# A change to a kernel

A Trainium2 kernel in raw Bass. Each change is traced through the code before it is run; then its result is given, and at the end why.

## The inputs

From the reference program:

~~~python
kernel_name = 'mk_prb_d1_jaxref_r8_866db7'
~~~

The reference program's inputs, by name, type and shape:

~~~text
L0_attn_x: float32 [8, 512, 128]
L0_attn_w_qkv: float32 [128, 3072]
L0_attn_w_out: float32 [1024, 128]
L0_attn_b_out: float32 [128]
L0_attn_logit_scale: float32 [16, 1, 1]
L0_ffn_Wqkv: float32 [6, 128, 3072]
L0_ffn_q_scale: float32 [6, 64]
L0_ffn_k_scale: float32 [6, 64]
L0_ffn_Wo: float32 [6, 1024, 128]
L0_ffn_ln_g: float32 [6, 128]
L0_ffn_ln_b: float32 [6, 128]
L0_ffn_W1: float32 [6, 128, 682]
L0_ffn_b1: float32 [6, 682]
L0_ffn_W2: float32 [6, 341, 128]
L0_ffn_b2: float32 [6, 128]
~~~

## The kernel

This version passes the check below. Parts that the changes do not touch are left out, as marked.

~~~python
from contextlib import ExitStack
import numpy as np
import concourse.bass as bass
from concourse import mybir
P = 128
ALU = mybir.AluOpType
ACT = mybir.ActivationFunctionType
F32 = mybir.dt.float32
I32 = mybir.dt.int32
BF16 = mybir.dt.bfloat16
X = mybir.AxisListType.X
DIM = 128
H, DH = 16, 64
PAIRS = H // 2
INNER = H * DH
WIN = 32
KEYS = 2 * WIN
SEQ = 512
NU = SEQ // P
NW = P // WIN
QK_SCALE = 8.0
MAX_LOG_SCALE = float(np.log(1.0 / 0.01))
NORM_FLOOR = 1e-24
EPS = 1e-5
FH = int(DIM * 4 * 2 / 3)
CH = [P, P, FH - 2 * P]
NC = len(CH)
ONES_ROW = 96
NEG = -1e30
RS = 11
RS_POOL = 12
TILES = H * NU
def build(nc, x_in, consts, a_logit, a_bout, a_wqk, a_wv, a_wo, l_wqk, l_wv, l_wo, l_scale, l_w1, l_w2, l_small, out):
    NB = x_in.shape[0]
    L = l_w1.shape[0]
    NBLK = NB * NU
    x_dram = x_in.rearrange("b (k p) d -> p (b k) d", p=P)
    out_dram = out.rearrange("b (k p) d -> b p k d", p=P)
    with ExitStack() as ctx:
        def sb(name, shape, dt=F32):
            return ctx.enter_context(nc.sbuf_tensor(name, shape, dt))
        credits = {}
        def sem(name, credit=0):
            s = ctx.enter_context(nc.semaphore(name))
            credits[name] = (s, credit)
            return s
        def at(name, n):
            return n + credits[name][1]
# ... lines 49 to 51 left out
        xsT = sb("xsT", [P, WIN + SEQ + 1])
        xdup = sb("xdup", [P, NW, 2, KEYS])
        xw = sb("xw", [P, NU, NW, DIM])
        qk = sb("qk", [P, 2 * INNER])
        sq = sb("sq", [P, 2 * INNER])
        t12 = sb("t12", [P, 4 * INNER])
# ... lines 58 to 74 left out
        onesd = sb("onesd", [P, P])
        ss = sb("ss", [P, 2 * H])
        c15 = sb("c15", [P, 2 * H])
        rn = sb("rn", [P, 2 * H])
        rt = sb("rt", [P, 2 * H])
# ... lines 80 to 84 left out
        st = sb("st", [P, NU, 6])
        agg = sb("agg", [P, NU, 2])
# ... lines 87 to 94 left out
        anm = sb("anm", [P, 4])
        aden = sb("aden", [P, 4])
        ardn = sb("ardn", [P, 4])
        w1 = sb("w1", [P, 2 * FH])
        w1s = sb("w1s", [P, 2 * FH])
        w2 = sb("w2", [P, NC, DIM])
        sm = sb("sm", [P, 2 + 2 * NC])
        b1s = sb("b1s", [P, 2 * NC])
        fh = sb("fh", [P, 2, NC, SEQ])
        ident = cst[:, 0:P]
# ... lines 105 to 114 left out
        qkA, sqA = (qk[:], t1), (sq[:], t2)
        qnA = (qn[:], xw[:].rearrange("p u w d -> p (u w d)"))
        xnT = xsT[:, WIN:WIN + SEQ]
        fin = qk[:, 0:SEQ]
        fT = qk[:, SEQ:2 * SEQ]
        fdg = qk[:, 2 * SEQ:3 * SEQ]
        fd = sq[:, 0:SEQ]
        fsq = sq[:, SEQ:2 * SEQ]
        fxn = sq[:, 2 * SEQ:3 * SEQ]
        fg = t12[:, 0:2 * SEQ].rearrange("p (s c) -> p s c", s=2)
        ps = ctx.enter_context(nc.psum_tensor("ps", [P, 8 * 512], F32))
        def bank(n, w=1):
            return ps[:, 512 * n:512 * (n + w)]
        pool0, pool1, pool2, pool3 = bank(0, 2), bank(2, 2), bank(4, 2), bank(6, 2)
# ... lines 129 to 188 left out
        l_sqq = sem("l_sqq", 1)
        l_sq = sem("l_sq", 1)
        l_ss = sem("l_ss", 1)
        l_rp = sem("l_rp", 2)
# ... lines 193 to 201 left out
        l_sub = sem("l_sub", 2)
# ... lines 203 to 213 left out
        l_x = sem("l_x", 1)
        f_w = sem("f_w")
        f_b = sem("f_b")
        f_bs = sem("f_bs")
        f_in = sem("f_in")
        f_xt = sem("f_xt", 1)
        f_T = sem("f_T")
        f_mu = sem("f_mu")
        f_d = sem("f_d")
        f_sq = sem("f_sq")
        f_var = sem("f_var")
        f_dg = sem("f_dg")
        f_bc = sem("f_bc")
        f_xn = sem("f_xn", 1)
        f_u = sem("f_u", 1)
        f_g = sem("f_g")
        f_h = sem("f_h", 2)
        f_o = sem("f_o", 2)
        f_x = sem("f_x", 2)
        s_fin = sem("s_fin")
        s_out = sem("s_out")
        def keys(odd, u):
            rows = slice(odd * DH, (odd + 1) * DH)
            return (kpad[rows].rearrange("p (a s) c -> p a s c", s=2)[:, :, odd, WIN + u * P:WIN + (u + 1) * P],
                    pool1[rows].rearrange("p (h c) -> p h c", h=PAIRS))
        def layer_blocks(eng, l, turn, after_first=None):
            g0 = l * NBLK
            for c in (-3, -2, -1):
                turn(g0, 0, c, False)
                if c == -3 and after_first:
                    after_first()
            if NB > 1:
                with eng.Fori(0, NB - 1) as b:
                    for c in range(NU):
                        turn(g0 + b * NU, b * NU, c, False)
            for c in range(NU):
                turn(g0 + (NB - 1) * NU, (NB - 1) * NU, c, True)
        def stages(c, last):
            return [c + k >= 0 and (not last or c + k < NU) for k in range(4)]
        def slot(h):
            return h % 2 * PAIRS + h // 2
        def heads(ap, n):
            return ap.rearrange("p (h d) -> p h d", h=n)
        def newton(pool, done, count, root, half, tmp):
            for step in range(RS_POOL):
                to, a, b, op = ((tmp, root, root, ALU.mult), (tmp, tmp, half, ALU.mult),
                                (tmp, c15[:], tmp, ALU.subtract), (root, root, tmp, ALU.mult))[step % 4]
                if step:
                    pool.wait_ge(done, count * RS_POOL + step)
                nc.gpsimd.tensor_tensor(to, a, b, op).then_inc(done, 1)
        def rsqrt(src, dst, tmp, calls, pre, const):
            steps = [0]
            def link(ins):
                steps[0] += 1
                ins.then_inc(s_rs, 1)
                if steps[0] < RS:
                    nc.vector.wait_ge(s_rs, calls * RS + steps[0])
            link(nc.vector.tensor_scalar(src[1], src[0], const, None, pre))
            v = src[1]
            link(nc.vector.tensor_scalar(dst.bitcast(I32), v.bitcast(I32), -0.5, float(0x5F3759DF), ALU.mult, ALU.add))
            for _ in range(3):
                link(nc.vector.scalar_tensor_tensor(out=tmp, in0=dst, scalar=-0.5, in1=dst, op0=ALU.mult, op1=ALU.mult))
                link(nc.vector.tensor_tensor(tmp, tmp, v, ALU.mult))
                link(nc.vector.scalar_tensor_tensor(out=dst, in0=tmp, scalar=1.5, in1=dst, op0=ALU.add, op1=ALU.mult))
        block = ctx.enter_context(nc.Block())
        @block.sync
        def _(sp):
            for s, credit in credits.values():
                if credit:
                    sp.sem_inc(s, credit)
            sp.dma_start(cst[:], consts[:, 0:P + 2 * KEYS]).then_inc(s_ld, 16)
            sp.dma_start(sc[:], a_logit.partition_broadcast(P)).then_inc(s_ld, 16)
            sp.dma_start(boutb[:], a_bout.partition_broadcast(P)).then_inc(s_ld, 16)
            sp.dma_start(tab[:].rearrange("p a b c d -> p (a b c d)"), consts[:, P + 2 * KEYS:]).then_inc(s_ld, 16)
            for b in range(NB):
                sp.dma_start(acc[:, b * SEQ:(b + 1) * SEQ].rearrange("p (k d) -> p k d", k=NU),
                             x_dram[:, b * NU:(b + 1) * NU, :]).then_inc(s_ld, 16)
            def attention_weights(wqk_dram, wv_dram, wo_dram):
                sp.dma_start(wqk[:], wqk_dram).then_inc(s_wa, 16)
                sp.dma_start(wv[:].rearrange("p h d -> p (h d)"), wv_dram).then_inc(s_wa, 16)
                sp.dma_start(wo[:].rearrange("p h d -> p (h d)"), wo_dram).then_inc(s_wa, 16)
            def layer_row(ap, l):
                return ap[bass.ds(l, 1)].rearrange("a p n -> (a p) n")
            def layer_attention_weights(l):
                attention_weights(layer_row(l_wqk, l), layer_row(l_wv, l), layer_row(l_wo, l))
            def ffn_weights(l):
                sp.dma_start(w1[:], layer_row(l_w1, l)).then_inc(s_wf, 16)
                sp.dma_start(w2[:].rearrange("p c d -> p (c d)"), layer_row(l_w2, l)).then_inc(s_wf, 16)
                sp.dma_start(sm[:], layer_row(l_small, l)).then_inc(s_wf, 16)
                sp.dma_start(qks[:].rearrange("p a d -> p (a d)"),
                             l_scale[bass.ds(l, 1)].rearrange("a n -> (a n)").partition_broadcast(P)).then_inc(s_wqs, 16)
            attention_weights(a_wqk, a_wv, a_wo)
            ffn_weights(0)
            sp.wait_ge(a_pj, 2 * NBLK)
            sp.wait_ge(s_m, 1)
            layer_attention_weights(0)
            if L > 1:
                with sp.Fori(1, L) as l:
                    sp.wait_ge(l_pk, l * NBLK)
                    layer_attention_weights(l)
                    sp.wait_ge(f_x, at("f_x", l * NB))
                    ffn_weights(l)
            with sp.Fori(0, NB) as b:
                sp.wait_ge(s_fin, b + 1)
                sp.dma_start(out_dram[bass.ds(b, 1)].rearrange("b p k d -> p (b k) d"),
                             x[:, bass.ds(b * SEQ, SEQ)].rearrange("p (k d) -> p k d", k=NU)).then_inc(s_out, 16)
            sp.wait_ge(s_out, 16 * NB)
        @block.gpsimd
        def _(pool):
            nc.gpsimd.memset(onesd[:], 1.0 / DIM).then_inc(s_avg, 1)
            nc.gpsimd.memset(c15[:], 1.5).then_inc(s_avg, 1)
            pool.wait_ge(s_avg, 2)
            with pool.Fori(0, NB) as b:
                pool.wait_ge(a_xn, b + 1)
                nc.gpsimd.tensor_copy(x[:, bass.ds(b * SEQ, SEQ)], xnn).then_inc(a_xcp, 1)
                for u in range(NU):
                    g = b * NU + u
                    pool.wait_ge(a_gs, g + 1)
                    newton(pool, a_rs, g, arn[:, u % 2], ass[:, u % 2], art[:, u % 2])
            pool.wait_ge(a_acc, at("a_acc", NB))
            nc.gpsimd.memset(xsT[:], 0.0).then_inc(s_zero, 1)
            nc.gpsimd.memset(kpad[:], 0.0).then_inc(s_zero, 1)
            def turn(g, lb, c, last):
                has = stages(c, last)
                if has[2]:
                    n = c + 2
                    pool.wait_ge(l_q, g + (n + 1))
                    pool.wait_ge(l_ss, at("l_ss", g + n))
                    nc.gpsimd.tensor_tensor(sq[:, 0:INNER], qk[:, 0:INNER], qk[:, 0:INNER], ALU.mult).then_inc(l_sqq, 1)
                    for i in range(2):
                        half = slice(i * INNER, (i + 1) * INNER)
                        pool.wait_ge(l_rp, at("l_rp", (g + n) * 2 + (i + 1)))
                        rotated = nc.gpsimd.tensor_tensor(t1[:, half], t1[:, half], t2[:, half], ALU.add)
                    rotated.then_inc(l_rot, 1)
                    pool.wait_ge(l_rot, g + (n + 1))
                    pool.wait_ge(l_gs, g + (n + 1))
                    newton(pool, l_rs, g + n, rn[:], ss[:], rt[:])
                if has[1]:
                    n = c + 1
                    pool.wait_ge(l_rd, g + (n + 1))
                    pool.wait_ge(l_pt, at("l_pt", g + n))
                    nc.gpsimd.tensor_tensor(heads(pn[:], H), heads(es[:], H),
                                            rden[:].unsqueeze(2).to_broadcast([P, H, KEYS]), ALU.mult).then_inc(l_p, 1)
            with pool.Fori(0, L) as l:
                layer_blocks(pool, l, turn)
        @block.scalar
        def _(act):
# ... lines 361 to 368 left out
            def copy_tokens(b):
                act.wait_ge(a_xt, b + 1)
                act.activation(xnT, ps_x, ACT.Copy).then_inc(a_xtsb, 1)
# ... lines 372 to 416 left out
            def windows(u):
                a = xsT[:, u * P:u * P + KEYS]
                return bass.AP(a.tensor, a.offset, [list(a.ap[0]), [WIN, NW], [1, KEYS]])
            def copy_y(count, odd, done_y, copied, src):
                act.wait_ge(done_y, count)
                act.activation(y[:].rearrange("p (a s) (w q) -> p s w a q", s=2, w=NW)[:, odd],
                               src.rearrange("p (w a q) -> p w a q", w=NW, a=PAIRS), ACT.Copy).then_inc(copied, 1)
            def turn(g, lb, c, last):
# ... lines 425 to 453 left out
                if has[2]:
                    n = c + 2
                    act.wait_ge(l_xw, g + (n + 1))
                    act.activation(xw[:, n % NU].rearrange("p w d -> p (w d)"), ps_x, ACT.Copy).then_inc(l_xwsb, 1)
                if has[2]:
                    n = c + 2
                    act.wait_ge(l_k, g + (n + 1))
                    act.wait_ge(l_ss, at("l_ss", g + n))
                    act.activation(sq[:, INNER:2 * INNER], qk[:, INNER:2 * INNER], ACT.Square).then_inc(l_sq, 1)
                if has[0]:
                    copy_y(g + (c + 1), 0, l_y0, l_y0sb, pool2)
                if has[3]:
# ... lines 466 to 469 left out
                    act.activation(xsT[DH:P, WIN + 1 + u * P:WIN + 1 + (u + 1) * P], ps_x[DH:P, 0:P],
                                   ACT.Copy).then_inc(l_xsT, 1)
                    act.wait_ge(l_xsT, g + (n + 1))
                    for twice in range(2):
# ... lines 474 to 477 left out
                if has[1]:
                    n = c + 1
                    act.wait_ge(l_sub, at("l_sub", g + (n + 1)))
                    act.activation(es[:], es[:], ACT.Exp, scale=QK_SCALE).then_inc(l_e, 1)
            def ffn_in(n, b):
                act.wait_ge(f_xt, at("f_xt", n))
                act.activation(fin, x[:, bass.ds(b * SEQ, SEQ)], ACT.Copy).then_inc(f_in, 1)
            def ffn_copy(n):
                act.wait_ge(f_xt, at("f_xt", n + 1))
                act.activation(fT[0:DH, :], bank(0)[0:DH, :], ACT.Copy)
                act.activation(fT[DH:P, 1:SEQ], bank(0)[DH:P, 0:SEQ - 1], ACT.Copy).then_inc(f_T, 1)
            def ffn_square(n):
                act.wait_ge(f_d, n + 1)
                act.activation(fsq, fd, ACT.Square).then_inc(f_sq, 1)
            def ffn_gelu(n, c):
                act.wait_ge(f_u, at("f_u", n * NC + (c + 1)))
                act.wait_ge(f_h, at("f_h", n * NC + (c - 1)))
                act.activation(fg[0:CH[c], c % 2], bank((5, 7, 5)[c])[0:CH[c], :], ACT.Gelu,
                               bias=b1s[0:CH[c], NC + c:NC + c + 1]).then_inc(f_g, 1)
            act.wait_ge(s_zero, 2)
            act.wait_ge(a_xcp, at("a_xcp", NB))
            with act.Fori(0, L) as l:
                act.wait_ge(f_x, at("f_x", l * NB))
                layer_blocks(act, l, turn)
                act.wait_ge(l_rp, at("l_rp", (l + 1) * NBLK * 2))
                act.wait_ge(l_sqq, at("l_sqq", (l + 1) * NBLK))
                act.wait_ge(l_x, at("l_x", l * NBLK + NU))
                ffn_in(l * NB, 0)
                act.wait_ge(f_xt, at("f_xt", l * NB + 1))
                act.activation(fT[DH:P, 0:1], xsT[DH:P, 0:1], ACT.Copy)
                ffn_copy(l * NB)
                act.wait_ge(l_x, at("l_x", (l + 1) * NBLK))
                ffn_in(l * NB + 1, 1)
                ffn_square(l * NB)
                ffn_copy(l * NB + 1)
                ffn_in(l * NB + 2, 2)
                act.wait_ge(f_bs, l + 1)
                def ffn_turn(n, b, ahead):
                    ffn_gelu(n, 0)
                    if ahead >= 1:
                        ffn_square(n + 1)
                    ffn_gelu(n, 1)
                    ffn_gelu(n, 2)
                    if ahead >= 2:
                        ffn_copy(n + 2)
                    if ahead >= 3:
                        ffn_in(n + 3, b + 3)
                with act.Fori(0, NB - 3) as b:
                    ffn_turn(l * NB + b, b, 3)
                for ahead in (2, 1, 0):
                    ffn_turn(l * NB + (NB - 1 - ahead), NB - 1 - ahead, ahead)
        @block.vector
        def _(dve):
            def fold(n):
                dve.wait_ge(s_m, n + 1)
                nc.vector.tensor_copy(mh[:].rearrange("p h d -> p (h d)"), bank(2, 4)).then_inc(s_msb, 1)
            dve.wait_ge(s_ld, 16 * (4 + NB))
            nc.vector.tensor_scalar(sc[:], sc[:], MAX_LOG_SCALE, None, ALU.min).then_inc(s_sc, 1)
            nc.vector.memset(fh[DH:P, :, NC - 1], 0.0).then_inc(s_row, 1)
            dve.wait_ge(s_row, 1)
            nc.vector.memset(fh[ONES_ROW:ONES_ROW + 1, :, NC - 1], 1.0).then_inc(s_row, 1)
            fold(0)
            dve.wait_ge(s_sc, 2)
            with dve.Fori(0, NB) as b:
                for u in range(NU):
                    if u == 0:
                        dve.wait_ge(a_mvc, at("a_mvc", b))
                    stat = nc.vector.bn_stats(st[:, u], acc[:, bass.ds(b * SEQ + u * P, P)])
                stat.then_inc(a_st, 1)
                dve.wait_ge(a_st, b + 1)
                nc.vector.memset(rt[:, 0:NU], 0.0)
                for u in range(NU):
                    stat = nc.vector.bn_aggr(agg[:, u], st[:, u])
                stat.then_inc(a_mv, 1)
                dve.wait_ge(a_mv, at("a_mv", b + 1))
                nc.vector.tensor_copy(mv[:, bass.ds(b * NU, NU)], agg[:]).then_inc(a_mvc, 1)
            dve.wait_ge(a_mvc, at("a_mvc", NB))
            rsqrt((mv[:, :, 1], av[:]), rstd[:], artmp[:], 0, ALU.add, EPS)
            dve.wait_ge(s_rs, RS)
            def normalize_tokens(b):
                tokens = acc[:, bass.ds(b * SEQ, SEQ)]
                dve.wait_ge(a_xcp, at("a_xcp", b))
                nc.vector.tensor_tensor(heads(xnn, NU), heads(tokens, NU),
                                        mv[:, bass.ds(b * NU, NU), 0:1].to_broadcast([P, NU, DIM]), ALU.subtract).then_inc(a_dev, 1)
                dve.wait_ge(a_dev, b + 1)
                nc.vector.tensor_tensor(heads(xnn, NU), heads(xnn, NU),
                                        rstd[:, bass.ds(b * NU, NU)].unsqueeze(2).to_broadcast([P, NU, DIM]),
                                        ALU.mult).then_inc(a_xn, 1)
            def attend(b, more):
                tokens = acc[:, bass.ds(b * SEQ, SEQ)]
                def norms(u):
                    g = b * NU + u
                    half = ass[:, u % 2]
                    dve.wait_ge(a_sq, g + 1)
                    nc.vector.tensor_reduce(half, heads(sqA[u % 2], 2 * H), X, ALU.add).then_inc(a_ss, 1)
                    dve.wait_ge(a_ss, g + 1)
                    nc.vector.tensor_scalar(half, half, NORM_FLOOR, 0.5, ALU.max, ALU.mult).then_inc(a_fl, 1)
                    dve.wait_ge(a_fl, g + 1)
                    nc.vector.tensor_scalar(arn[:, u % 2].bitcast(I32), half.bitcast(I32), -0.5,
                                            float(0x5F3759DF - (1 << 22)), ALU.mult, ALU.add).then_inc(a_gs, 1)
                def normalize(u):
                    g, v = b * NU + u, u % 2
                    dve.wait_ge(a_rs, (g + 1) * RS_POOL)
                    dve.wait_ge(a_t, at("a_t", (g - 1) * 2))
                    nc.vector.tensor_tensor(heads(qnA[v], 2 * H), heads(qkA[v], 2 * H),
                                            arn[:, v].unsqueeze(2).to_broadcast([P, 2 * H, DH]), ALU.mult).then_inc(a_qn, 1)
# ... lines 584 to 614 left out
            FIRST = 1
            def scale_tables(l):
                dve.wait_ge(s_wqs, (l + 1) * 16)
                nc.vector.tensor_tensor(tabl[:, 0].rearrange("p b c d -> p b (c d)"), tab[:, 0].rearrange("p b c d -> p b (c d)"),
                                        qks[:].rearrange("p c d -> p (c d)").unsqueeze(1).to_broadcast([P, NU, 2 * DH]),
                                        ALU.mult)
                for lo, hi in ((0, DH // 2), (DH // 2, 0)):
                    t = nc.vector.tensor_tensor(tabl[:, 1, :, :, lo:lo + DH // 2], tab[:, 1, :, :, lo:lo + DH // 2],
                                                qks[:, :, hi:hi + DH // 2].unsqueeze(1).to_broadcast([P, NU, 2, DH // 2]),
                                                ALU.mult)
                t.then_inc(s_tab, 1)
                dve.wait_ge(s_tab, l + 1)
            def turn(g, lb, c, last):
                has = stages(c, last)
                def odd_keys(n):
                    dve.wait_ge(l_tk, at("l_tk", g + (n + 1)))
                    nc.vector.tensor_copy(*keys(1, n % NU)).then_inc(l_kT2, 1)
# ... lines 632 to 666 left out
                if has[1]:
                    n = c + 1
                    dve.wait_ge(l_e, g + (n + 1))
                    nc.vector.tensor_reduce(den[:], heads(es[:], H), X, ALU.add).then_inc(l_den, 1)
                    dve.wait_ge(l_den, g + (n + 1))
                    nc.vector.reciprocal(rden[:], den[:]).then_inc(l_rd, 1)
                if has[0]:
                    n = c
                    dve.wait_ge(l_o, at("l_o", g + (n + 1)))
                    xb = x[:, bass.ds((lb + n) * DIM, DIM)]
                    nc.vector.tensor_tensor(xb, xb, ps_out[:, 0:DIM], ALU.add).then_inc(l_x, 1)
                if has[2]:
                    n = c + 2
                    dve.wait_ge(l_rs, (g + (n + 1)) * RS_POOL)
                    dve.wait_ge(l_tk, at("l_tk", g + n))
                    nc.vector.tensor_tensor(heads(qn[:], 2 * H), heads(t1, 2 * H),
                                            rn[:].unsqueeze(2).to_broadcast([P, 2 * H, DH]), ALU.mult).then_inc(l_qn, 1)
            def ffn_bias(l):
                dve.wait_ge(s_wf, (l + 1) * 48)
                nc.vector.tensor_scalar(w1s[:], w1[:], sm[:, 0:1], None, ALU.mult).then_inc(f_w, 1)
                dve.wait_ge(f_b, l + 1)
                for half in range(2):
                    c0 = half * NC
                    nc.vector.tensor_tensor(b1s[:, c0:c0 + NC - 1], sm[:, 2 + c0:1 + c0 + NC], bank(1)[:, c0:c0 + NC - 1], ALU.add)
                    last = nc.vector.tensor_tensor(b1s[0:CH[-1], c0 + NC - 1:c0 + NC], sm[0:CH[-1], 1 + c0 + NC:2 + c0 + NC],
                                                   bank(1)[0:CH[-1], c0 + NC - 1:c0 + NC], ALU.add)
                last.then_inc(f_bs, 1)
                dve.wait_ge(f_bs, l + 1)
            def ffn_deviation(n):
                dve.wait_ge(f_mu, n + 1)
                dve.wait_ge(f_xn, at("f_xn", n))
                nc.vector.tensor_tensor(fd, fT, bank(1), ALU.subtract).then_inc(f_d, 1)
            def ffn_rstd(n):
                dve.wait_ge(f_var, n + 1)
                rsqrt((bank(2)[:, 0:NU], ss[:, 0:NU]), rn[:, 0:NU], rt[:, 0:NU], n + FIRST, ALU.add, EPS)
                dve.wait_ge(s_rs, (n + (FIRST + 1)) * RS)
                for k in range(NU):
                    dg = nc.vector.tensor_scalar(fdg[:, k * P:(k + 1) * P], ident, rn[:, k:k + 1], float(DIM),
                                                 ALU.mult, ALU.mult)
                dg.then_inc(f_dg, 1)
            def ffn_norm(n):
                dve.wait_ge(f_bc, n + 1)
                dve.wait_ge(f_u, at("f_u", n * NC))
                nc.vector.tensor_tensor(fxn, fd, bank(3), ALU.mult).then_inc(f_xn, 1)
            def ffn_gate(n, parity, c):
                dve.wait_ge(f_g, n * NC + (c + 1))
                if c == 0:
                    dve.wait_ge(f_o, at("f_o", n - 1))
                nc.vector.scalar_tensor_tensor(out=fh[0:CH[c], parity, c], in0=bank((4, 6, 4)[c])[0:CH[c], :],
                                               scalar=b1s[0:CH[c], c:c + 1], in1=fg[0:CH[c], c % 2],
                                               op0=ALU.add, op1=ALU.mult).then_inc(f_h, 1)
            def ffn_add(n, b):
                dve.wait_ge(f_o, at("f_o", n + 1))
                xb = x[:, bass.ds(b * SEQ, SEQ)]
                nc.vector.tensor_tensor(xb, xb, bank(6), ALU.add).then_inc(f_x, 1)
            with dve.Fori(0, L) as l:
                fold(l + 1)
                scale_tables(l)
                layer_blocks(dve, l, turn)
                n0 = l * NB
                ffn_bias(l)
                ffn_deviation(n0)
                ffn_rstd(n0)
                ffn_norm(n0)
                def ffn_turn(b, parity, first=False, last=False):
                    n = l * NB + b
                    if not last:
                        ffn_deviation(n + 1)
                    ffn_gate(n, parity, 0)
                    ffn_gate(n, parity, 1)
                    if not last:
                        ffn_rstd(n + 1)
                    ffn_gate(n, parity, 2)
                    if not last:
                        ffn_norm(n + 1)
                    if not first:
                        ffn_add(n - 1, b - 1)
                ffn_turn(0, 0, first=True)
                with dve.Fori(0, NB // 2 - 1) as pair:
# ... lines 746 to 748 left out
                ffn_add(l * NB + (NB - 1), NB - 1)
            dve.wait_ge(f_x, at("f_x", L * NB))
            with dve.Fori(0, NB) as b:
                xb = x[:, bass.ds(b * SEQ, SEQ)]
                nc.vector.tensor_tensor(xb, xb, acc[:, bass.ds(b * SEQ, SEQ)], ALU.add).then_inc(s_fin, 1)
        @block.tensor
        def _(pe):
            def fold(n):
                pe.wait_ge(s_wa, (n + 1) * 48)
                for h in range(H):
                    rows = slice(h % 2 * DH, (h % 2 + 1) * DH)
                    to = slot(h)
                    m = nc.tensor.matmul(bank(2 + to // 4)[:, to % 4 * DIM:(to % 4 + 1) * DIM], wv[rows, h // 2], wo[rows, h // 2],
                                         start=True, stop=True)
                m.then_inc(s_m, 1)
            def project(src, i, pool):
                for s in range(2):
                    m = nc.tensor.matmul(pool[:, s * 512:(s + 1) * 512], src,
                                         wqk[:, i * INNER + s * 512:i * INNER + (s + 1) * 512], start=True, stop=True)
                return m
            def transposes(i, pool, src):
                for a in range(PAIRS):
                    t = nc.tensor.transpose(pool[:, a * P:(a + 1) * P], src[:, i * INNER + a * P:i * INNER + (a + 1) * P], ident)
                return t
# ... lines 773 to 778 left out
            def transpose_tokens(b):
                pe.wait_ge(a_xn, b + 1)
                for u in range(NU):
                    t = nc.tensor.transpose(ps_x[:, u * P:(u + 1) * P], xnn[:, u * P:(u + 1) * P], ident)
                t.then_inc(a_xt, 1)
# ... lines 784 to 798 left out
                def scores(n):
                    h, qb = n // NU, n % NU
                    rows = slice(h % 2 * DH, (h % 2 + 1) * DH)
                    if n >= 3:
                        pe.wait_ge(a_e, b * TILES + (n - 2))
                    nc.tensor.matmul(bank(sbank[n % 3]), qTA[rows, h // 2, qb * P:(qb + 1) * P], kTA[rows, h // 2, :],
                                     start=True, stop=True).then_inc(a_s, 1)
# ... lines 806 to 841 left out
            def turn(g, lb, c, last):
# ... lines 843 to 915 left out
                if has[0]:
                    n = c
                    pe.wait_ge(l_y0sb, at("l_y0sb", g + (n + 1)))
                    pe.wait_ge(l_x, at("l_x", g + n))
                    for odd in range(2):
                        if odd:
# ... lines 922 to 925 left out
            def windows_times(odd, n, pool):
                rows = slice(odd * KEYS, (odd + 1) * KEYS)
                for w in range(NW):
                    m = nc.tensor.matmul(pool[:, w * PAIRS * WIN:(w + 1) * PAIRS * WIN], xw[rows, n % NU, w],
                                         pT[rows, :, w * WIN:(w + 1) * WIN], start=True, stop=True)
                return m
            def ffn_transpose(n):
                pe.wait_ge(f_in, n + 1)
                for k in range(NU):
                    t = nc.tensor.transpose(bank(0)[:, k * P:(k + 1) * P], fin[:, k * P:(k + 1) * P], ident)
                t.then_inc(f_xt, 1)
            def ffn_mean(n):
                pe.wait_ge(f_T, n + 1)
                nc.tensor.matmul(bank(1), onesd[:], fT, start=True, stop=True).then_inc(f_mu, 1)
            def ffn_variance(n):
                pe.wait_ge(f_sq, n + 1)
                for k in range(NU):
                    m = nc.tensor.matmul(bank(2)[:, k:k + 1], fsq[:, k * P:(k + 1) * P], onesd[:, 0:1], start=True, stop=True)
                m.then_inc(f_var, 1)
            def ffn_spread(n):
                pe.wait_ge(f_dg, n + 1)
                nc.tensor.matmul(bank(3), onesd[:], fdg, start=True, stop=True).then_inc(f_bc, 1)
            def ffn_up(n, c):
                if c == 0:
                    pe.wait_ge(f_xn, at("f_xn", n + 1))
                elif c == 1:
                    pe.wait_ge(f_x, at("f_x", n - 1))
                else:
                    pe.wait_ge(f_h, at("f_h", n * NC + 1))
                for half in range(2):
                    m = nc.tensor.matmul(bank((4, 6, 4)[c] + half)[0:CH[c], :],
                                         w1s[:, half * FH + c * P:half * FH + c * P + CH[c]], fxn, start=True, stop=True)
                m.then_inc(f_u, 1)
            def ffn_down(n, parity, done):
                pe.wait_ge(f_h, at("f_h", done))
                for k in range(NU):
                    for c in range(NC):
                        rows = P if c < NC - 1 else ONES_ROW + 1
                        m = nc.tensor.matmul(bank(6)[:, k * DIM:(k + 1) * DIM], fh[0:rows, parity, c, k * P:(k + 1) * P],
                                             w2[0:rows, c], start=(c == 0), stop=(c == NC - 1))
                m.then_inc(f_o, 1)
            with pe.Fori(0, L) as l:
                fold(l + 1)
                layer_blocks(pe, l, turn, after_first=lambda: pe.wait_ge(s_msb, l + 2))
                pe.wait_ge(l_sub, at("l_sub", (l + 1) * NBLK))
                ffn_transpose(l * NB)
                pe.wait_ge(l_x, at("l_x", (l + 1) * NBLK))
                pe.wait_ge(s_wf, (l + 1) * 48)
                pe.wait_ge(f_w, l + 1)
# ... lines 975 to 977 left out
                        m = nc.tensor.matmul(bank(1)[0:CH[c], col:col + 1],
                                             w1[:, half * FH + c * P:half * FH + c * P + CH[c]], sm[:, 1:2], start=True, stop=True)
                m.then_inc(f_b, 1)
                pe.wait_ge(f_bs, l + 1)
                ffn_mean(l * NB)
                ffn_transpose(l * NB + 1)
                ffn_variance(l * NB)
                ffn_spread(l * NB)
                def ffn_turn(b, parity, ahead, first=False):
                    n = l * NB + b
                    ffn_up(n, 0)
                    if ahead >= 1:
                        ffn_mean(n + 1)
                    ffn_up(n, 1)
                    if ahead >= 1:
                        ffn_variance(n + 1)
                    ffn_up(n, 2)
                    if ahead >= 2:
                        ffn_transpose(n + 2)
                    if not first:
                        ffn_down(n - 1, 1 - parity, n * NC + 2)
                    if ahead >= 1:
                        ffn_spread(n + 1)
                ffn_turn(0, 0, 2, first=True)
                with pe.Fori(0, NB // 2 - 2) as pair:
                    ffn_turn(pair * 2 + 1, 1, 2)
                    ffn_turn(pair * 2 + 2, 0, 2)
                ffn_turn(NB - 3, 1, 2)
                ffn_turn(NB - 2, 0, 1)
                ffn_turn(NB - 1, 1, 0)
                pe.wait_ge(f_x, at("f_x", l * NB + (NB - 1)))
                ffn_down(l * NB + (NB - 1), 1, (l + 1) * NB * NC)
def constants():
    q = np.arange(P)[:, None]
    key = np.arange(KEYS)[None, :]
    inside = (q % WIN <= key) & (key <= q % WIN + WIN)
    first = inside & ((q >= WIN) | (key >= WIN))
    masks = [np.where(m, 0.0, NEG) for m in (first, inside)]
    half = np.arange(0, DH, 2, dtype=np.float32)
    inv_freq = (np.float32(1.0) / np.float32(10000.0) ** (half / np.float32(DH))).astype(np.float32)
    t = np.arange(SEQ, dtype=np.float32)
    freqs = t[:, None] * inv_freq[None, :]
    freqs = np.concatenate([freqs, freqs], -1)
    base = (half + np.float32(0.4 * DH)) / np.float32(1.4 * DH)
    scale = base[None, :] ** ((t - SEQ // 2) / np.float32(WIN // 2))[:, None]
    scale = np.concatenate([scale, scale], -1)
    sign = np.where(np.arange(DH) < DH // 2, -1.0, 1.0)
    cos, sin = np.cos(freqs), np.sin(freqs) * sign
    tables = np.stack([np.stack([cos * scale, cos / scale], 1), np.stack([sin * scale, sin / scale], 1)])
    tables = tables.reshape(2, NU, P, 2, DH).transpose(2, 0, 1, 3, 4).reshape(P, -1)
    return np.ascontiguousarray(np.concatenate([np.eye(P)] + masks + [tables], 1).astype(np.float32))
def pairs_of_heads(w):
    lead = w.shape[:-2]
    n = w.shape[-1]
    w = w.reshape(*lead, PAIRS, P, n)
    return np.ascontiguousarray(np.moveaxis(w, -3, -2)).reshape(*lead, P, PAIRS * n)
def kernel(**inputs):
# ... lines 1035 to 1039 left out
    L = wqkv.shape[0]
# ... lines 1041 to 1047 left out
    for half in range(2):
# ... lines 1049 to 1069 left out
    aps = {k: nc.dram_tensor(f"in_{k}", v.shape, F32, kind="ExternalInput").ap() for k, v in arrays.items()}
    out = nc.dram_tensor("out_0_dram", x_in.shape, F32, kind="ExternalOutput").ap()
# ... lines 1072 to 1075 left out
~~~

## The check

Each version is built for the chip and then run in the instruction-level simulator with its race detector on. The run must end, and the outputs must be finite and agree with the reference within bounds. A version can fail by a data race, a semaphore race, a deadlock, NaN or inf, wrong values, a read of memory that it has not written, or a refusal by the build. The simulator fills memory that was never written with NaN and refuses most reads of bytes that still belong to an earlier tile. The race detector takes semaphore waits and drains, with what follows from them, as order. Queue order serves between TensorE's matmuls and transposes, except in the row-tile case below; on another engine it does not order a compute instruction's write after an earlier compute instruction's read, whatever the distance. It also counts as data races, when nothing orders them, two engines on one PSUM bank and 32-partition quadrant, reads included; two matmuls from different row tiles of one tiling mode into one bank and quadrant; and two Pool instructions in which different Q7 cores both read or both write the same 16 partitions, the cores being counted from each operand's start partition. A wait on an engine's compute instruction covers its earlier compute instructions. Most reads of SBUF or PSUM bytes last written under another tensor's name are refused, padding included.

## Change 1, to the kernel above

~~~diff
--- before.py
+++ after.py
@@ -95,6 +95,7 @@
         anm = sb("anm", [P, 4])
         aden = sb("aden", [P, 4])
         ardn = sb("ardn", [P, 4])
+        xsh = sb("xsh", [P, NU, DIM])
         w1 = sb("w1", [P, 2 * FH])
         w1s = sb("w1s", [P, 2 * FH])
         w2 = sb("w2", [P, NC, DIM])
@@ -115,13 +116,9 @@
         qkA, sqA = (qk[:], t1), (sq[:], t2)
         qnA = (qn[:], xw[:].rearrange("p u w d -> p (u w d)"))
         xnT = xsT[:, WIN:WIN + SEQ]
-        fin = qk[:, 0:SEQ]
-        fT = qk[:, SEQ:2 * SEQ]
-        fdg = qk[:, 2 * SEQ:3 * SEQ]
-        fd = sq[:, 0:SEQ]
-        fsq = sq[:, SEQ:2 * SEQ]
+        fnt = sq[:, 0:SEQ]
         fxn = sq[:, 2 * SEQ:3 * SEQ]
-        fg = t12[:, 0:2 * SEQ].rearrange("p (s c) -> p s c", s=2)
+        fg = t12[:, 0:NC * SEQ].rearrange("p (s c) -> p s c", s=NC)
         ps = ctx.enter_context(nc.psum_tensor("ps", [P, 8 * 512], F32))
         def bank(n, w=1):
             return ps[:, 512 * n:512 * (n + w)]
@@ -215,16 +212,13 @@
         f_w = sem("f_w")
         f_b = sem("f_b")
         f_bs = sem("f_bs")
-        f_in = sem("f_in")
-        f_xt = sem("f_xt", 1)
+        f_zero = sem("f_zero")
+        f_ld = sem("f_ld")
+        f_st = sem("f_st")
+        f_mv = sem("f_mv")
+        f_xn = sem("f_xn", 1)
+        f_xt = sem("f_xt")
         f_T = sem("f_T")
-        f_mu = sem("f_mu")
-        f_d = sem("f_d")
-        f_sq = sem("f_sq")
-        f_var = sem("f_var")
-        f_dg = sem("f_dg")
-        f_bc = sem("f_bc")
-        f_xn = sem("f_xn", 1)
         f_u = sem("f_u", 1)
         f_g = sem("f_g")
         f_h = sem("f_h", 2)
@@ -307,12 +301,26 @@
             sp.wait_ge(a_pj, 2 * NBLK)
             sp.wait_ge(s_m, 1)
             layer_attention_weights(0)
+            def shifted_tokens(l):
+                def load(b):
+                    rows = x[:, bass.ds(b * SEQ, SEQ)].rearrange("p (k d) -> p k d", k=NU)
+                    sp.dma_start(xsh[:, :, 0:DH], rows[:, :, 0:DH]).then_inc(f_ld, 16)
+                    sp.dma_start(xsh[1:P, :, DH:DIM], rows[0:P - 1, :, DH:DIM]).then_inc(f_ld, 16)
+                    sp.dma_start(xsh[0:1, 1:NU, DH:DIM], rows[P - 1:P, 0:NU - 1, DH:DIM]).then_inc(f_ld, 16)
+                sp.wait_ge(l_x, at("l_x", l * NBLK + NU))
+                load(0)
+                with sp.Fori(1, NB) as b:
+                    sp.wait_ge(f_xn, at("f_xn", l * NB + b))
+                    load(b)
+            sp.wait_ge(f_zero, 1)
             if L > 1:
                 with sp.Fori(1, L) as l:
                     sp.wait_ge(l_pk, l * NBLK)
                     layer_attention_weights(l)
+                    shifted_tokens(l - 1)
                     sp.wait_ge(f_x, at("f_x", l * NB))
                     ffn_weights(l)
+            shifted_tokens(L - 1)
             with sp.Fori(0, NB) as b:
                 sp.wait_ge(s_fin, b + 1)
                 sp.dma_start(out_dram[bass.ds(b, 1)].rearrange("b p k d -> p (b k) d"),
@@ -479,53 +487,30 @@
                     n = c + 1
                     act.wait_ge(l_sub, at("l_sub", g + (n + 1)))
                     act.activation(es[:], es[:], ACT.Exp, scale=QK_SCALE).then_inc(l_e, 1)
-            def ffn_in(n, b):
-                act.wait_ge(f_xt, at("f_xt", n))
-                act.activation(fin, x[:, bass.ds(b * SEQ, SEQ)], ACT.Copy).then_inc(f_in, 1)
             def ffn_copy(n):
-                act.wait_ge(f_xt, at("f_xt", n + 1))
-                act.activation(fT[0:DH, :], bank(0)[0:DH, :], ACT.Copy)
-                act.activation(fT[DH:P, 1:SEQ], bank(0)[DH:P, 0:SEQ - 1], ACT.Copy).then_inc(f_T, 1)
-            def ffn_square(n):
-                act.wait_ge(f_d, n + 1)
-                act.activation(fsq, fd, ACT.Square).then_inc(f_sq, 1)
+                act.wait_ge(f_xt, n + 1)
+                act.activation(fxn, bank(0), ACT.Copy).then_inc(f_T, 1)
             def ffn_gelu(n, c):
                 act.wait_ge(f_u, at("f_u", n * NC + (c + 1)))
-                act.wait_ge(f_h, at("f_h", n * NC + (c - 1)))
-                act.activation(fg[0:CH[c], c % 2], bank((5, 7, 5)[c])[0:CH[c], :], ACT.Gelu,
+                act.wait_ge(f_h, at("f_h", (n - 1) * NC + (c + 1)))
+                act.activation(fg[0:CH[c], c], bank((5, 7, 3)[c])[0:CH[c], :], ACT.Gelu,
                                bias=b1s[0:CH[c], NC + c:NC + c + 1]).then_inc(f_g, 1)
             act.wait_ge(s_zero, 2)
             act.wait_ge(a_xcp, at("a_xcp", NB))
             with act.Fori(0, L) as l:
                 act.wait_ge(f_x, at("f_x", l * NB))
                 layer_blocks(act, l, turn)
-                act.wait_ge(l_rp, at("l_rp", (l + 1) * NBLK * 2))
-                act.wait_ge(l_sqq, at("l_sqq", (l + 1) * NBLK))
-                act.wait_ge(l_x, at("l_x", l * NBLK + NU))
-                ffn_in(l * NB, 0)
-                act.wait_ge(f_xt, at("f_xt", l * NB + 1))
-                act.activation(fT[DH:P, 0:1], xsT[DH:P, 0:1], ACT.Copy)
                 ffn_copy(l * NB)
-                act.wait_ge(l_x, at("l_x", (l + 1) * NBLK))
-                ffn_in(l * NB + 1, 1)
-                ffn_square(l * NB)
-                ffn_copy(l * NB + 1)
-                ffn_in(l * NB + 2, 2)
                 act.wait_ge(f_bs, l + 1)
-                def ffn_turn(n, b, ahead):
+                def ffn_turn(n, more):
                     ffn_gelu(n, 0)
-                    if ahead >= 1:
-                        ffn_square(n + 1)
                     ffn_gelu(n, 1)
                     ffn_gelu(n, 2)
-                    if ahead >= 2:
-                        ffn_copy(n + 2)
-                    if ahead >= 3:
-                        ffn_in(n + 3, b + 3)
-                with act.Fori(0, NB - 3) as b:
-                    ffn_turn(l * NB + b, b, 3)
-                for ahead in (2, 1, 0):
-                    ffn_turn(l * NB + (NB - 1 - ahead), NB - 1 - ahead, ahead)
+                    if more:
+                        ffn_copy(n + 1)
+                with act.Fori(0, NB - 1) as b:
+                    ffn_turn(l * NB + b, True)
+                ffn_turn(l * NB + (NB - 1), False)
         @block.vector
         def _(dve):
             def fold(n):
@@ -533,6 +518,7 @@
                 nc.vector.tensor_copy(mh[:].rearrange("p h d -> p (h d)"), bank(2, 4)).then_inc(s_msb, 1)
             dve.wait_ge(s_ld, 16 * (4 + NB))
             nc.vector.tensor_scalar(sc[:], sc[:], MAX_LOG_SCALE, None, ALU.min).then_inc(s_sc, 1)
+            nc.vector.memset(xsh[0:1, 0, DH:DIM], 0.0).then_inc(f_zero, 1)
             nc.vector.memset(fh[DH:P, :, NC - 1], 0.0).then_inc(s_row, 1)
             dve.wait_ge(s_row, 1)
             nc.vector.memset(fh[ONES_ROW:ONES_ROW + 1, :, NC - 1], 1.0).then_inc(s_row, 1)
@@ -692,53 +678,47 @@
                                                    bank(1)[0:CH[-1], c0 + NC - 1:c0 + NC], ALU.add)
                 last.then_inc(f_bs, 1)
                 dve.wait_ge(f_bs, l + 1)
-            def ffn_deviation(n):
-                dve.wait_ge(f_mu, n + 1)
-                dve.wait_ge(f_xn, at("f_xn", n))
-                nc.vector.tensor_tensor(fd, fT, bank(1), ALU.subtract).then_inc(f_d, 1)
-            def ffn_rstd(n):
-                dve.wait_ge(f_var, n + 1)
-                rsqrt((bank(2)[:, 0:NU], ss[:, 0:NU]), rn[:, 0:NU], rt[:, 0:NU], n + FIRST, ALU.add, EPS)
+            def ffn_norm(n):
+                dve.wait_ge(f_ld, (n + 1) * 48)
+                for k in range(NU):
+                    stat = nc.vector.bn_stats(st[:, k], xsh[:, k])
+                stat.then_inc(f_st, 1)
+                dve.wait_ge(f_st, n + 1)
+                nc.vector.memset(rt[:, 0:NU], 0.0)
+                for k in range(NU):
+                    stat = nc.vector.bn_aggr(agg[:, k], st[:, k])
+                stat.then_inc(f_mv, 1)
+                dve.wait_ge(f_mv, n + 1)
+                rsqrt((agg[:, :, 1], ss[:, 0:NU]), rn[:, 0:NU], rt[:, 0:NU], n + FIRST, ALU.add, EPS)
                 dve.wait_ge(s_rs, (n + (FIRST + 1)) * RS)
+                dve.wait_ge(f_T, n)
                 for k in range(NU):
-                    dg = nc.vector.tensor_scalar(fdg[:, k * P:(k + 1) * P], ident, rn[:, k:k + 1], float(DIM),
-                                                 ALU.mult, ALU.mult)
-                dg.then_inc(f_dg, 1)
-            def ffn_norm(n):
-                dve.wait_ge(f_bc, n + 1)
-                dve.wait_ge(f_u, at("f_u", n * NC))
-                nc.vector.tensor_tensor(fxn, fd, bank(3), ALU.mult).then_inc(f_xn, 1)
+                    norm = nc.vector.tensor_scalar(fnt[:, k * P:(k + 1) * P], xsh[:, k], agg[:, k, 0:1], rn[:, k:k + 1],
+                                                   ALU.subtract, ALU.mult)
+                norm.then_inc(f_xn, 1)
             def ffn_gate(n, parity, c):
                 dve.wait_ge(f_g, n * NC + (c + 1))
                 if c == 0:
                     dve.wait_ge(f_o, at("f_o", n - 1))
-                nc.vector.scalar_tensor_tensor(out=fh[0:CH[c], parity, c], in0=bank((4, 6, 4)[c])[0:CH[c], :],
-                                               scalar=b1s[0:CH[c], c:c + 1], in1=fg[0:CH[c], c % 2],
+                nc.vector.scalar_tensor_tensor(out=fh[0:CH[c], parity, c], in0=bank((4, 6, 2)[c])[0:CH[c], :],
+                                               scalar=b1s[0:CH[c], c:c + 1], in1=fg[0:CH[c], c],
                                                op0=ALU.add, op1=ALU.mult).then_inc(f_h, 1)
             def ffn_add(n, b):
                 dve.wait_ge(f_o, at("f_o", n + 1))
                 xb = x[:, bass.ds(b * SEQ, SEQ)]
-                nc.vector.tensor_tensor(xb, xb, bank(6), ALU.add).then_inc(f_x, 1)
+                nc.vector.tensor_tensor(xb, xb, bank(1), ALU.add).then_inc(f_x, 1)
             with dve.Fori(0, L) as l:
                 fold(l + 1)
                 scale_tables(l)
                 layer_blocks(dve, l, turn)
-                n0 = l * NB
+                ffn_norm(l * NB)
                 ffn_bias(l)
-                ffn_deviation(n0)
-                ffn_rstd(n0)
-                ffn_norm(n0)
                 def ffn_turn(b, parity, first=False, last=False):
                     n = l * NB + b
                     if not last:
-                        ffn_deviation(n + 1)
-                    ffn_gate(n, parity, 0)
-                    ffn_gate(n, parity, 1)
-                    if not last:
-                        ffn_rstd(n + 1)
-                    ffn_gate(n, parity, 2)
-                    if not last:
                         ffn_norm(n + 1)
+                    for c in range(NC):
+                        ffn_gate(n, parity, c)
                     if not first:
                         ffn_add(n - 1, b - 1)
                 ffn_turn(0, 0, first=True)
@@ -930,45 +910,30 @@
                                          pT[rows, :, w * WIN:(w + 1) * WIN], start=True, stop=True)
                 return m
             def ffn_transpose(n):
-                pe.wait_ge(f_in, n + 1)
+                pe.wait_ge(f_xn, at("f_xn", n + 1))
                 for k in range(NU):
-                    t = nc.tensor.transpose(bank(0)[:, k * P:(k + 1) * P], fin[:, k * P:(k + 1) * P], ident)
+                    t = nc.tensor.transpose(bank(0)[:, k * P:(k + 1) * P], fnt[:, k * P:(k + 1) * P], ident)
                 t.then_inc(f_xt, 1)
-            def ffn_mean(n):
-                pe.wait_ge(f_T, n + 1)
-                nc.tensor.matmul(bank(1), onesd[:], fT, start=True, stop=True).then_inc(f_mu, 1)
-            def ffn_variance(n):
-                pe.wait_ge(f_sq, n + 1)
-                for k in range(NU):
-                    m = nc.tensor.matmul(bank(2)[:, k:k + 1], fsq[:, k * P:(k + 1) * P], onesd[:, 0:1], start=True, stop=True)
-                m.then_inc(f_var, 1)
-            def ffn_spread(n):
-                pe.wait_ge(f_dg, n + 1)
-                nc.tensor.matmul(bank(3), onesd[:], fdg, start=True, stop=True).then_inc(f_bc, 1)
             def ffn_up(n, c):
                 if c == 0:
-                    pe.wait_ge(f_xn, at("f_xn", n + 1))
-                elif c == 1:
-                    pe.wait_ge(f_x, at("f_x", n - 1))
-                else:
-                    pe.wait_ge(f_h, at("f_h", n * NC + 1))
+                    pe.wait_ge(f_T, n + 1)
+                pe.wait_ge(f_h, at("f_h", (n - 1) * NC + (c + 1)))
                 for half in range(2):
-                    m = nc.tensor.matmul(bank((4, 6, 4)[c] + half)[0:CH[c], :],
+                    m = nc.tensor.matmul(bank((4, 6, 2)[c] + half)[0:CH[c], :],
                                          w1s[:, half * FH + c * P:half * FH + c * P + CH[c]], fxn, start=True, stop=True)
                 m.then_inc(f_u, 1)
             def ffn_down(n, parity, done):
                 pe.wait_ge(f_h, at("f_h", done))
+                pe.wait_ge(f_x, at("f_x", n))
                 for k in range(NU):
                     for c in range(NC):
                         rows = P if c < NC - 1 else ONES_ROW + 1
-                        m = nc.tensor.matmul(bank(6)[:, k * DIM:(k + 1) * DIM], fh[0:rows, parity, c, k * P:(k + 1) * P],
+                        m = nc.tensor.matmul(bank(1)[:, k * DIM:(k + 1) * DIM], fh[0:rows, parity, c, k * P:(k + 1) * P],
                                              w2[0:rows, c], start=(c == 0), stop=(c == NC - 1))
                 m.then_inc(f_o, 1)
             with pe.Fori(0, L) as l:
                 fold(l + 1)
                 layer_blocks(pe, l, turn, after_first=lambda: pe.wait_ge(s_msb, l + 2))
-                pe.wait_ge(l_sub, at("l_sub", (l + 1) * NBLK))
-                ffn_transpose(l * NB)
                 pe.wait_ge(l_x, at("l_x", (l + 1) * NBLK))
                 pe.wait_ge(s_wf, (l + 1) * 48)
                 pe.wait_ge(f_w, l + 1)
@@ -978,34 +943,21 @@
                         m = nc.tensor.matmul(bank(1)[0:CH[c], col:col + 1],
                                              w1[:, half * FH + c * P:half * FH + c * P + CH[c]], sm[:, 1:2], start=True, stop=True)
                 m.then_inc(f_b, 1)
+                ffn_transpose(l * NB)
                 pe.wait_ge(f_bs, l + 1)
-                ffn_mean(l * NB)
-                ffn_transpose(l * NB + 1)
-                ffn_variance(l * NB)
-                ffn_spread(l * NB)
-                def ffn_turn(b, parity, ahead, first=False):
+                def ffn_turn(b, parity, first=False, last=False):
                     n = l * NB + b
-                    ffn_up(n, 0)
-                    if ahead >= 1:
-                        ffn_mean(n + 1)
-                    ffn_up(n, 1)
-                    if ahead >= 1:
-                        ffn_variance(n + 1)
-                    ffn_up(n, 2)
-                    if ahead >= 2:
-                        ffn_transpose(n + 2)
+                    for c in range(NC):
+                        ffn_up(n, c)
+                    if not last:
+                        ffn_transpose(n + 1)
                     if not first:
-                        ffn_down(n - 1, 1 - parity, n * NC + 2)
-                    if ahead >= 1:
-                        ffn_spread(n + 1)
-                ffn_turn(0, 0, 2, first=True)
-                with pe.Fori(0, NB // 2 - 2) as pair:
-                    ffn_turn(pair * 2 + 1, 1, 2)
-                    ffn_turn(pair * 2 + 2, 0, 2)
-                ffn_turn(NB - 3, 1, 2)
-                ffn_turn(NB - 2, 0, 1)
-                ffn_turn(NB - 1, 1, 0)
-                pe.wait_ge(f_x, at("f_x", l * NB + (NB - 1)))
+                        ffn_down(n - 1, 1 - parity, n * NC)
+                ffn_turn(0, 0, first=True)
+                with pe.Fori(0, NB // 2 - 1) as pair:
+                    ffn_turn(pair * 2 + 1, 1)
+                    ffn_turn(pair * 2 + 2, 0)
+                ffn_turn(NB - 1, 1, last=True)
                 ffn_down(l * NB + (NB - 1), 1, (l + 1) * NB * NC)
 def constants():
     q = np.arange(P)[:, None]
~~~

### Trace

1. Hunks in order.
- `xsh` is added, [P, 4, 128] F32, 2048 bytes per partition.
- `fin`, `fT`, `fdg`, `fd` and `fsq` go. `fnt = sq[:, 0:512]` arrives, `fxn` stays at sq 1024:1536, and `fg` becomes three slots in t12 0:1536.
- Semaphores `f_zero`, `f_ld`, `f_st`, `f_mv` are added. `f_xt` loses its credit, and `f_xn` keeps credit 1.
- SP gains `shifted_tokens`, three SBUF-to-SBUF DMAs per batch.
- ACT loses `ffn_in` and `ffn_square`; it copies bank 0 to `fxn` and runs gelu from banks 5, 7, 3.
- DVE gains a memset of `xsh`, LayerNorm by bn_stats, gates from banks 4, 6, 2, and an add from bank 1.
- PE loses mean, variance and spread; transposes read `fnt`, ups write 4/5, 6/7, 2/3, and down writes bank 1.

2. Does `xsh` hold the old shifted tokens? Token t is k*128+p. Channels 0:64 are copied straight. For channels 64:128, rows 1..127 take rows 0..126. Row 0 of k=1..3 takes row 127 of k=0..2. Row 0 of k=0 is the memset zero. These are the values the removed `fT[DH:P, 1:SEQ]` copy and the zero column gave, and every byte has a writer. SP waits `f_zero` before any load and DVE then waits `f_ld`, so the memset is ordered before bn_stats. The DMA destinations avoid those 64 elements. Partitions move through dim 0 only and the last dim is contiguous, which the Trainium skill's page on DMA asks for.

3. The `f_ld` count. Each load adds 3*16 = 48, and DVE waits `(n + 1) * 48`. The skill's DMA page warns that in-flight DMAs sharing a semaphore can fill each other's count. Here DVE waits for the total of all three, and load n+1 is issued only after `f_xn` at l*NB+b+1 (credit in), which is after norm n. First trip 48, second 96, at a layer change l*NB*48+48. The total cannot be met early.

4. Overwriting `xsh` and reading `x`. Load(0) of layer l waits `l_x` for l*NBLK+4 blocks. DVE issues that add after the previous layer's last norm, so the old reads are covered. It reads batch 0 of `x`, whose four blocks are finished; later turns write other columns. Loads b >= 1 wait a norm that follows all of DVE's `layer_blocks`. The write in `ffn_add(n)` comes after norm n, and norm n already waited load n. Both directions are ordered.

5. The DVE norm chain. bn_stats writes `st`; `f_st` is waited before bn_aggr; `f_mv` is waited before rsqrt reads `agg[:, :, 1]`. Norm n reads `agg` and `rn`, and bn_aggr of n+1 rewrites `agg` after the `f_st` wait, which covers norm n. `rn` is rewritten later still. The old `st` is read by a bn_aggr already waited for. rsqrt has 1+1+9 = 11 links, so `(n + 2) * RS` is right with FIRST = 1. Pool's use of `rn`, `rt`, `ss` ended under DVE's `l_rs` wait. The two pointer scalars are both F32 and start at partition 0: legal. The factor DIM cancelled the 1/DIM in `onesd`, and both the factor and the matmuls that read `onesd` are gone.

6. `fnt`. DVE waits `f_T` n before writing it: copy n-1 is done, hence transposes n-1. Pool's squares in sq 0:1024 finished before its `l_rs` increments. `fxn` in the ACT half is written after f_xn -> f_xt, behind DVE's reductions.

7. `fxn` against the ups. `ffn_copy(n+1)` waits `f_xt` n+2, raised by transposes issued after the ups of n. The skill's tensor page says matmuls complete in order, so those reads are over. Bank 0: transpose n+1 follows PE's wait for `f_T` n+1. Both close.

8. Banks of the ups. `f_h` is waited at (n-1)*3+(c+1)+2. For n=0 that is 0, 1, 2, met by the credit of 2; for n=1 it is 3, 4, 5, meaning gates 0, 1, 2 of batch 0. Gate c implies gelu c, so both banks of the pair are free. ACT's same wait frees `fg` slot c. The widened `fg` lies over `t1`, last read by DVE's `qn` multiply before `f_xn`.

9. Bank 1. `ffn_bias` reads it before `f_bs`, and downs come after. `ffn_down(n)` waits `f_x` for n adds, so the previous reader is done, and `f_h` at (n+1)*3+2, so all three gates are done. The add waits `f_o` n+1. The parity buffer is reused after `f_o` n-1, whose down was two batches earlier.

10. Can the engines wait in a ring? At layer start DVE's norm waits SP's load, which needs `l_x` and, on SP's queue, `l_pk` at (l+1)*NBLK (l*NBLK for the last layer) and the adds of the earlier layers (`f_x` at l*NB). Then come `f_w`, `f_b`, the transpose and `f_bs`. In a middle turn n: ups(n) need gates n-1 and copy n; norm n+1 needs copy n; transpose n+1 needs norm n+1; down(n-1) needs gates n-1 and add n-2. Add n-2 is in DVE turn n-1 and needs down n-2 from PE turn n-1. No ring. The last down waits `f_x` NB-1, given in DVE's last turn. `ffn_weights(l)` waits all adds of l-1 after SP has issued all its loads, so SP does not stall itself.

11. Removed waits. ACT's `l_rp`, `l_sqq` and `l_x` guarded its writes of `fin` over `qk`, and nothing writes there now. PE's `l_sub` preceded bank 0; PE now waits the full `l_x` and `f_xn`, later in DVE's order.

12. Next layer. PE's `fold` writes banks 2 to 5 after the final down's wait for all gates, so banks 2 and 3 are free. Bank 1 may still be under the last `ffn_add` when PE enters turn c=-3, before `s_msb`. Which bank `ps_x` occupies, and whether that turn waits on `f_x`, lies in left-out lines of `build` and `turn`. ACT does wait `f_x` at l*NB. This cannot be settled from the printed lines, and no printed line shows a conflict.

13. Space grows by 2 KiB per partition; the total cannot be formed.

14. Weighing: no printed fault was found. The riskiest new access is the DMA load of `xsh` from `x`, closed by `dve.wait_ge(f_ld, (n + 1) * 48)` and `sp.wait_ge(f_xn, at("f_xn", l * NB + b))`. The residual risk is a race on bank 1 at the layer boundary. The forecast is a pass.

Verdict before the run: it passes the check (chance of passing: 78 in 100).

### Result

The version passed the check.

## Why change 1 passed

A near version failed with a data race:

~~~text
RaceCondition: Single-core race (core 0)
WRITE(t12) without proper synchronization with prior op READ(t12) which is DVE instruction #2874, but this WRITE is only synchronized with DVE instructions through #2873.
Prior Instruction I-4473 : DVE TensorScalarPtr wait:S[f_g]>=R[DVE_tmp_4470] out=[dt.float32@fh_set+1024:[[3072, 85], [1, 512]]] in=[dt.float32@ps_set+1024:[[4096, 85], [1, 512]], dt.float32@b1s_set+2:[[6, 85], [1, 1]], dt.float32@t12_set:[[4096, 85], [1, 512]]] op0=AluOpType.add reverse0=False op1=AluOpType.mult reverse1=False apply_transpose=False is_tensor_scalar_addr=False is_scalar_tensor_tensor=True is_tensor_tensor_scan=False negate_second_output=False  update:S[f_h]++1
[cut]
~~~

From that version to this one (the hunks that bear on the fault; 2 others are left out):

~~~diff
--- before.py
+++ after.py
@@ -119,5 +119,5 @@
         fnt = sq[:, 0:SEQ]
         fxn = sq[:, 2 * SEQ:3 * SEQ]
-        fg = t12[:, 0:2 * SEQ].rearrange("p (s c) -> p s c", s=2)
+        fg = t12[:, 0:NC * SEQ].rearrange("p (s c) -> p s c", s=NC)
         ps = ctx.enter_context(nc.psum_tensor("ps", [P, 8 * 512], F32))
         def bank(n, w=1):
@@ -490,6 +493,6 @@
             def ffn_gelu(n, c):
                 act.wait_ge(f_u, at("f_u", n * NC + (c + 1)))
-                act.wait_ge(f_h, at("f_h", n * NC + (c - 1)))
-                act.activation(fg[0:CH[c], c % 2], bank((5, 7, 3)[c])[0:CH[c], :], ACT.Gelu,
+                act.wait_ge(f_h, at("f_h", (n - 1) * NC + (c + 1)))
+                act.activation(fg[0:CH[c], c], bank((5, 7, 3)[c])[0:CH[c], :], ACT.Gelu,
                                bias=b1s[0:CH[c], NC + c:NC + c + 1]).then_inc(f_g, 1)
             act.wait_ge(s_zero, 2)
@@ -698,5 +702,5 @@
                     dve.wait_ge(f_o, at("f_o", n - 1))
                 nc.vector.scalar_tensor_tensor(out=fh[0:CH[c], parity, c], in0=bank((4, 6, 2)[c])[0:CH[c], :],
-                                               scalar=b1s[0:CH[c], c:c + 1], in1=fg[0:CH[c], c % 2],
+                                               scalar=b1s[0:CH[c], c:c + 1], in1=fg[0:CH[c], c],
                                                op0=ALU.add, op1=ALU.mult).then_inc(f_h, 1)
             def ffn_add(n, b):
~~~

The near version broke at the reuse of `fg` across batches. The near version kept two slots, `c % 2`, and the wait `n * NC + (c - 1)`. For c=0 of batch n+1 that asks for 3n+2 gates, so gates 0 and 1 of batch n, while gate 2 of batch n still reads slot 0.

The message fits. The earlier read covers 85 partitions, takes bank 2 (`ps_set+1024`) and `t12_set` at offset 0, which is gate c=2. The write is ordered only through the DVE instruction before it. The writer is cut off in the message; likely it is the next batch's c=0 Gelu.

The unchanged kernel had the same slots and wait. There `ffn_norm(n + 1)` followed `ffn_gate(n, parity, 2)`, and `ffn_up(n + 1, 0)` waited for its `f_xn`, so `f_u` carried the order. This change puts the norm before the gates and loses it.

Now `fg[0:CH[c], c]` gives each chunk its own slot, and `(n - 1) * NC + (c + 1)` waits for that slot's own previous gate. The rule, from the stated check and the message: a write must be ordered by semaphores after an earlier read on another engine.

The trace in hindsight. The forecast was right. Step 8 decided it: it recounts the `f_h` waits as 0, 1, 2 then 3, 4, 5 and frees `fg` slot c by ACT's same wait. Step 14 ranked the `xsh` load as riskiest, though the near run broke at `fg`.

Step 3 is false in "load n+1 is issued only after `f_xn`": `load(0)` of a layer waits for `l_x` at `l * NBLK + NU` instead. Step 4 supplies that order, so the count still holds. Step 11 is false in giving ACT's `l_x` wait the job of guarding writes over `qk`: it preceded ACT's reads of `x` in `ffn_in`. Those reads are now SP's loads, which step 4 orders, so the removal is still safe.

Step 8's overlay on `t1` and step 12's `ps_x` rest on left-out lines. The pass settles bank 1 at the layer boundary and the unformed space total of step 13 for the checker; the chip was not run.

To carry over. When a change moves a producer ahead of the consumers it used to follow, recount each rotating buffer's reuse across the batch boundary. With three chunks in two slots, the write must be ordered after the last reader of that slot, by a wait that names it or by one that carries the order, as `f_u` did in the unchanged kernel.
